# A change to a kernel

A Trainium2 kernel in Tile. Each change is traced through the code before it is run; then its result is given, and at the end why.

## The inputs

From the reference program:

~~~python
kernel_name = 'mk_gnn_preln_d1_gnn_r8_06bf6d'
_drawn_inputs = setup_inputs
def setup_inputs(seed: int=0):
    np.random.seed(seed)
    _w = jnp.asarray
    def _rec_inputs():
        import jax
        import jax.numpy as jnp
        _gk = jax.random.key(seed)
        x = -0.0003713 + 1 * jax.random.normal(jax.random.fold_in(_gk, 1), (12500, 256), jnp.float32)
        _s = jax.random.randint(jax.random.fold_in(_gk, 2), (100000,), 0, 12500, jnp.int32)
        _d = jax.random.randint(jax.random.fold_in(_gk, 3), (100000,), 0, 12500, jnp.int32)
        _loop = jnp.arange(12500, dtype=jnp.int32)
        src = jnp.concatenate([_s, _d, _loop])
        dst = jnp.concatenate([_d, _s, _loop])
        _o = jnp.argsort(dst, stable=True)
        src = src[_o]
        dst = dst[_o]
        edge_type_8 = jax.random.randint(jax.random.fold_in(_gk, 12), (212500,), 0, 8, jnp.int32)
        return (x, src, dst, edge_type_8)
    x, src, dst, edge_type_8 = _rec_inputs()
    def _L0_gnn_setup():
        import jax, jax.numpy as jnp
        import numpy as np
        N_NODES = 6250
        N_EDGES = 100000
        IN_FEAT = 256
        OUT_FEAT = 256
        NUM_RELS = 8
        ALPHA = 0.5
        key = jax.random.key(seed)
        k1, k2, k3, k4, k5, k6 = jax.random.split(key, 6)
        x = jax.random.normal(k1, (N_NODES, IN_FEAT), dtype=jnp.float32)
        edge_index = jax.random.randint(k2, (2, N_EDGES), 0, N_NODES, dtype=jnp.int64)
        edge_type = jax.random.randint(k3, (N_EDGES,), 0, NUM_RELS, dtype=jnp.int64)
        gain = float(np.sqrt(2.0))
        lim_w = gain * float(np.sqrt(6.0 / (IN_FEAT + OUT_FEAT)))
        weight = jax.random.uniform(k4, (NUM_RELS, IN_FEAT, OUT_FEAT), dtype=jnp.float32, minval=-lim_w, maxval=lim_w)
        loop_weight = jax.random.uniform(k5, (IN_FEAT, OUT_FEAT), dtype=jnp.float32, minval=-lim_w, maxval=lim_w)
        h_bias = jnp.zeros((OUT_FEAT,), dtype=jnp.float32)
        return {'edge_index': edge_index, 'x': x, 'edge_type': edge_type, 'weight': weight, 'h_bias': h_bias, 'loop_weight': loop_weight}
    _L0_gnn_all = _L0_gnn_setup()
    _L0_gnn_in = {k: v for k, v in _L0_gnn_all.items() if k in ('weight', 'h_bias', 'loop_weight')}
    del _L0_gnn_all
    return {'x': x, 'src': src, 'dst': dst, 'edge_type_8': edge_type_8, 'L0_gnn_weight': _L0_gnn_in['weight'], 'L0_gnn_h_bias': _L0_gnn_in['h_bias'], 'L0_gnn_loop_weight': _L0_gnn_in['loop_weight']}
def setup_inputs(seed=0):
    import zlib
    import numpy as np
    out = dict(_drawn_inputs(seed))
    spreads = {'L0_gnn_h_bias': (0.0, 0.31)}
    factors = {}
    for name, (base, spread) in spreads.items():
        noise = np.random.default_rng([zlib.crc32(name.encode()), seed]).standard_normal(out[name].shape)
        drawn = base * np.exp(spread * noise) if base else spread * noise
        out[name] = jnp.asarray(drawn.astype(out[name].dtype))
    for name, factor in factors.items():
        out[name] = (out[name] * factor).astype(out[name].dtype)
    return out
~~~

## The kernel

This version passes the check below. Parts that the changes do not touch are left out, as marked.

~~~python
import dataclasses
from contextlib import ExitStack
import concourse.bass as bass
import concourse.tile as tile
from concourse import mybir
from concourse.masks import make_identity, make_lower_triangular
from concourse._compat import with_exitstack
F32 = mybir.dt.float32
BF16 = mybir.dt.bfloat16
U8 = mybir.dt.uint8
I32 = mybir.dt.int32
AF = mybir.ActivationFunctionType
ALU = mybir.AluOpType
AX = mybir.AxisListType
PSUM = bass.MemoryType.PSUM
DRAM = bass.MemoryType.DRAM
SYNC_DEP = mybir.DependencyInfo(mybir.DependencyClass.Sync, mybir.DependencyReason.DATA)
DVE = mybir.EngineType.DVE
SP = mybir.EngineType.SP
ACT = mybir.EngineType.Activation
P = 128
EPS = 1e-5
# ... lines 23 to 29 stand in the diff
SHIFT = 7
LASTS = 22
PLACES = 32
TURNS = 256
NEAR = 8
WIN = 22
TAPER = 1
REACH = ((0, 13), (5, 17))
GROUP = 128
SLOTS = 6
CLEARED = 3
RING = GROUP * SLOTS
# ... lines 42 to 49 left out
CLOSE = 8
# ... lines 51 to 63 left out
PAIR = 2
# ... lines 65 to 70 left out
BATCH = 4
# ... lines 72 to 81 left out
ROOM = 5
SHARE = 1.15
OVERDUE = 24
REGS = 16
class Plan:
    def __init__(self, N, E):
        U = PAIR * P
        first = RAW * U
        self.parts = []
        if E > first:
            size = int((P * U - SPARE) * E / (E - N))
# ... lines 93 to 99 stand in the diff
        self.NT = NU * PAIR - (1 if self.EU <= P else 0)
        a = size / P if E > first else EDGES
        self.rate = N / E * a
# ... lines 103 to 109 stand in the diff
        self.starts = [0, *range(rest, N, GROUP)] if rest else list(range(0, N, GROUP))
        self.ends = self.starts[1:] + [N]
        self.NG = len(self.starts)
        self.last = [
            min([NU - 1, *(int((e + 2 - b) / a) + 1 for a, b in self.low)]) for e in self.ends]
        self.last[-1] = NU - 1
        self.first = [
            max(0, min(int((s - WIN - 2 - b) / a) for a, b in self.high) - 1) if s else 0
            for s in self.starts]
        self.blocks = [
            [k for k in range(1, NB)
# ... lines 121 to 128 stand in the diff
    E = src.shape[0]
    KC = D // P
    R = w.shape[2] // D
    with tc.tile_pool(name="gd", bufs=1, space=DRAM) as gd, \
            tc.tile_pool(name="gc", bufs=1) as gc, \
            tc.tile_pool(name="gs", bufs=1) as gs, \
            tc.tile_pool(name="gp", bufs=1, space=PSUM) as gp:
        hx = gd.tile([N * R, D], F32, name="hx")
        acc = gd.tile([N + P, D], F32, name="gacc")
        before = gc.tile([P, P], F32, name="before")
        make_lower_triangular(nc, before, val=1.0, diag=False)
        spare = gc.tile([P, 1], F32, name="spare")
        nc.gpsimd.iota(spare, pattern=[[0, 1]], base=N, channel_multiplier=1,
# ... lines 142 to 145 left out
        def at(a, start, n):
            return a[start : start + n] if isinstance(start, int) else a[bass.ds(start, n)]
        def nodes(d0, n):
            hr = gs.tile([P, D], F32, name="g_hr")
            nc.sync.dma_start(hr[:n], at(h32, d0, n))
            xr = gs.tile([P, D], F32, name="g_xr")
            nc.sync.dma_start(xr[:n], at(x, d0, n))
# ... lines 153 to 162 left out
            nc.sync.dma_start(at(acc, d0, n), xr[:n])
# ... lines 164 to 171 left out
            nc.sync.dma_start(
                at(hx.rearrange("(n r) d -> n r d", r=R), d0, n), hs[:n])
        def edges(e0, n):
            column = [[1, n], [1, 1]]
            c = {}
            for name, a in (("s", src), ("d", dst), ("t", etype)):
                i = gs.tile([P, 1], I32, name=f"g_{name}")
                nc.sync.dma_start(i[:n], at(a, e0, n).rearrange("(p q) -> p q", q=1))
# ... lines 180 to 182 left out
            nc.sync.dma_start(row[:n, :n], at(dst, e0, n).unsqueeze(0).to_broadcast([n, n]))
# ... lines 184 to 191 left out
            nc.vector.tensor_sub(away[:n], spare[:n], c["d"][:n])
# ... lines 193 to 209 left out
        for body, total in ((nodes, N), (edges, E)):
# ... lines 211 to 215 left out
        nc.sync.dma_start(out, acc[:N])
# ... lines 217 to 228 left out
):
    nc = tc.nc
    N, D = x.shape
    E = src.shape[0]
    R = weight.shape[0]
# ... lines 234 to 236 left out
    assert all(o + n <= WIN for o, n in REACH)
    assert KC * R * WIN <= 512
    plan = Plan(N, E)
    NT = plan.NT
    U = PAIR * P
    NU = plan.NU
    EU = plan.EU
    NB = plan.NB
    TB, SB = (R - 1).bit_length(), SHIFT
    assert R == 1 << TB and N << (TB + SB) < 1 << 24
    assert RAW <= P and RAW % REGS == 0 and WIDE - U < 1 << SB and BEFORE + EDGES < WIDE and PAIR * BEFORE <= WIDE - U
# ... lines 248 to 250 left out
    h32 = dram.tile([N, D], F32, name="h32")
    h32_bytes = h32.bitcast(U8).rearrange("n d -> (n d)").unsqueeze(0)
    const = ctx.enter_context(tc.tile_pool(name="const", bufs=1))
# ... lines 254 to 258 left out
    low = const.tile([P, NB], F32, name="low")
    high = const.tile([P, NB], F32, name="high")
    counts = const.tile([P, NB], F32, name="counts")
    line = const.tile([P, XG * GROUP], F32, name="line")
# ... lines 263 to 268 left out
    own = const.tile([P, 2], F32, name="own")
# ... lines 270 to 272 left out
    NK = -(-(N + plan.skew) // RING)
    wraps = const.tile([P, NK], F32, name="wraps")
    def row_of(u):
        return (0, u) if u < RAW else (1 + (u - RAW) // P, (u - RAW) % P)
    NARROWED = max(0, (row_of(NU - 1)[1] + 1 - TAPER) // PAIR * PAIR)
# ... lines 278 to 285 left out
    with ExitStack() as main:
# ... lines 287 to 292 left out
        small = main.enter_context(tc.tile_pool(name="small", bufs=4))
# ... lines 294 to 296 left out
        marks = main.enter_context(tc.tile_pool(name="marks", bufs=1))
        selves = main.enter_context(tc.tile_pool(name="selves", bufs=SLOTS + 1))
        types = main.enter_context(tc.tile_pool(name="types", bufs=2))
        ps_e = main.enter_context(tc.tile_pool(name="ps_e", bufs=1, space=PSUM))
        banks = [ps_e.tile([P, 512], F32, name=f"ps{i}") for i in range(BANKS)]
        ps_c = main.enter_context(tc.tile_pool(name="ps_c", bufs=1, space=PSUM))
        fixed = ps_c.tile([P, 512], F32, name="fixed")
        iota_f = fixed[:, :C]
        packed = fixed[:, C : C + WIDE].bitcast(I32)
        assert C + WIDE <= 512
        ps_d = main.enter_context(tc.tile_pool(name="ps_d", bufs=1, space=PSUM))
        pt = ps_d.tile([P, 512], F32, name="pt")
        ps_o = main.enter_context(tc.tile_pool(name="ps_o", bufs=1, space=PSUM))
# ... lines 310 to 316 stand in the diff
        landings = [tc.alloc_semaphore(f"landed{i}") for i in range(LANDINGS)]
        landed = {}
        state = {"h32": None}
        runs = {}
        def in_run(kind, i, last):
            name, count = runs.get(kind, (None, 0))
            key = f"{kind}{count}"
            if last:
                if name is not None:
                    tc.declare_fence(i.ins, group=key)
                runs[kind] = (None, count + 1)
# ... lines 328 to 335 left out
        def fill_in(b):
            nat = filled_in[b] = natural()
            nat["spans"] = small.tile([P, 2], I32, name="spans")
            if b == NB - 1:
                rows_ = plan.parts[b - 1][2]
                for name in "std":
                    nc.vector.memset(nat[name][(rows_ - 1) // 64 * 64 :], N if name == "d" else 0)
                nc.vector.memset(nat["spans"][:, 1:2], N)
        def load_indices(b):
# ... lines 345 to 347 left out
            if b == 0:
                for name, a in (("s", src), ("d", dst), ("t", etype)):
                    nc.sync.dma_start(nat[name][:, :U], bass.AP(
                        tensor=a.tensor, offset=a.offset, ap=[[U, P], [1, U]]))
                return nat
            start, stop, rows_ = plan.parts[b - 1]
            half = rows_ // 2
            tail = b == NB - 1
            back = stop - (rows_ - half) * EDGES - BEFORE
            for name, a, more in (("s", src, 0), ("d", dst, 1), ("t", etype, 0)):
                for r, n, begin in ((0, half, start - BEFORE), (half, rows_ - half - tail, back)):
                    nc.sync.dma_start(nat[name][r : r + n, : WIDE + more], bass.AP(
                        tensor=a.tensor, offset=a.offset + begin, ap=[[EDGES, n], [1, WIDE + more]]))
                if tail:
                    begin = stop - EDGES - BEFORE
                    nc.sync.dma_start(
                        nat[name][rows_ - 1 : rows_, : E - begin],
                        a[begin:E].rearrange("(p q) -> p q", p=1))
# ... lines 366 to 370 left out
        def turned(got, cols, to):
# ... lines 372 to 376 left out
            return [lambda: shared(
                turn, [(2, lambda: nc.vector.tensor_copy(to(), pt[:, :U]))], wait=SETTLE)]
        def work_tile(got, name, tag, dtype=F32):
            got[name] = ep.tile(
                [P, U if tag == 3 else WIDE], dtype, tag=f"work{tag}", name=name)
            return got[name]
        def core(got, name):
            return got[name][:, BEFORE : BEFORE + EDGES]
# ... lines 385 to 390 left out
        def compacted(got, bit, bits, n):
            def step(k):
# ... lines 393 to 397 left out
            return [lambda k=k: step(k) for k in range(bits)]
        def sources(b, got):
            if b == 0:
                def copy():
                    nc.vector.tensor_copy(work_tile(got, "sf", 2)[:, :U], got["s"][:, :U])
                return [copy, *turned(
                    got, "sf", lambda: gidx.setdefault(b, idx.tile([P, U], I32, name="gidx")))]
# ... lines 405 to 407 left out
            def layout():
                start, stop, n = plan.parts[b - 1]
# ... lines 410 to 413 left out
                nc.vector.tensor_scalar(
                    steps[:, v], rank, float(EDGES - U), float(-BEFORE), op0=ALU.mult, op1=ALU.add)
                nc.vector.scalar_tensor_tensor(
                    steps[:, v], later[:, v], float((U - EDGES) * n), steps[:, v],
                    op0=ALU.mult, op1=ALU.add)
                nc.vector.tensor_scalar(
                    own[:, v], rank, float(half - 1), float(stop - start - n * EDGES),
                    op0=ALU.is_equal, op1=ALU.mult)
                nc.vector.tensor_scalar(own[:, v], own[:, v], float(EDGES), None, op0=ALU.add)
                if n < P:
                    beyond = small.tile([P, 1], F32, name="beyond")
                    nc.vector.tensor_scalar(
                        beyond, rank, float(n), float(-EDGES - 1), op0=ALU.is_ge, op1=ALU.mult)
                    nc.vector.tensor_tensor(own[:, v], own[:, v], beyond, op=ALU.add)
            def spans():
                start, stop, n = plan.parts[b - 1]
# ... lines 430 to 438 left out
                nc.vector.tensor_scalar(
                    got["again"], apart, float(n * U - (stop - start)), middle[:, v],
# ... lines 441 to 457 left out
            def unpacks():
                nc.vector.tensor_single_scalar(
                    work_tile(got, "from", 5, I32)[:, :U], packed[:, :U], TB + SB,
                    op=ALU.logical_shift_right)
                nc.vector.tensor_scalar(
                    work_tile(got, "sf", 2)[:, :U], got["from"][:, :U], 0.0, float(N - 1),
                    op0=ALU.max, op1=ALU.min)
                nc.vector.tensor_single_scalar(
                    work_tile(got, "rest", 3, I32)[:, :U], packed[:, :U], (1 << (TB + SB)) - 1,
# ... lines 467 to 469 left out
            return [rises, *([layout] if fresh else []), spans, stays, shifts, codes, packs, *compacted(got, TB, SB, WIDE), unpacks,
                    *turned(got, "sf", lambda: gidx.setdefault(b, idx.tile([P, U], I32, name="gidx"))),
                    *kept_sources(b, got)]
        def last_edges(b, got):
            if b == 0:
                return []
            def selves_():
                nc.vector.tensor_tensor(
                    work_tile(got, "same", 5)[:, :EDGES], core(got, "s"), core(got, "d"),
                    op=ALU.is_equal)
            def ends():
                nc.vector.scalar_tensor_tensor(
                    work_tile(got, "end", 2)[:, :EDGES], core(got, "rise"), 1.0, got["same"][:, :EDGES],
                    op0=ALU.is_equal, op1=ALU.mult)
            def ours():
                got["ends"] = small.tile([P, 1], F32, name="number")
# ... lines 486 to 501 left out
                stops[b] = small.tile([P, 1], F32, name="ends")
                nc.vector.tensor_tensor(stops[b], firsts[b], got["ends"], op=ALU.add)
# ... lines 504 to 512 left out
            def begins():
                at = work_tile(got, "at", 0, I32)[:, :LASTS]
# ... lines 515 to 524 left out
        def columns(b, got):
# ... lines 526 to 528 left out
            def bases():
                if b == 0:
                    got["first"] = got["d"][:, 0:1]
                else:
# ... lines 533 to 535 left out
                    got["first"] = small.tile([P, 1], F32, name="first")
                    nc.vector.tensor_tensor(got["first"], up, got["from_"], op=ALU.add)
                got["base"] = small.tile([P, 1], F32, name="base")
                nc.vector.tensor_scalar(
                    got["base"], got["first"], low[:, b : b + 1], high[:, b : b + 1],
                    op0=ALU.max, op1=ALU.min)
            def plain():
                nc.vector.tensor_scalar(
                    work_tile(got, "col", 2)[:, :U], got["d"][:, :U], got["base"], None,
# ... lines 545 to 555 left out
            def plain_typed():
                nc.vector.scalar_tensor_tensor(
                    got["col"][:, :U], got["col"][:, :U], float(R), got["t"][:, :U],
# ... lines 559 to 564 left out
            def plain_sum():
                nc.vector.memset(counts[:, b : b + 1], 0.0)
                nc.vector.tensor_reduce(
                    counts[:RAW, b : b + 1], got["there"][:RAW, :U], AX.X, ALU.add)
            def offs():
                off = small.tile([P, 1], F32, name="off")
                nc.vector.tensor_tensor(off, got["from_"], got["base"], op=ALU.subtract)
                got["add"] = small.tile([P, PAIR], F32, name="add")
                for i, (_, o, _) in enumerate(halves):
# ... lines 574 to 577 left out
            def fits():
                fit = got["fit"] = small.tile([P, 1], F32, name="fit")
                nc.vector.scalar_tensor_tensor(
                    core(got, "stay"), line[:, :EDGES], got["own"], core(got, "stay"),
                    op0=ALU.is_lt, op1=ALU.mult, accum_out=fit)
                nc.vector.tensor_scalar(
                    fit, fit, got["ends"], got["own"], op0=ALU.add, op1=ALU.is_equal)
                far = small.tile([P, 4], F32, name="far")
                checks = [(got["again"], 0, U)]
                nc.vector.tensor_tensor(far[:, 0:1], got["first"], got["base"], op=ALU.subtract)
# ... lines 588 to 591 left out
                checks += [(far[:, i : i + 1], least, greatest) for i, least, greatest in (
                    (0, 0, WIN), (1, -NEAR, WIN), (2, 0, WIDE - U), (3, 0, WIDE - U))]
# ... lines 594 to 598 left out
            def there():
                nc.vector.tensor_scalar(
                    work_tile(got, "there", 1)[:, :U], line[:, :U], got["again"], None, op0=ALU.is_ge)
            def moved():
                work_tile(got, "col", 2)
                for i, (h, _, _) in enumerate(halves):
                    nc.vector.tensor_scalar(
                        got["col"][:, h], got["rest"][:, h], got["add"][:, i : i + 1], 0.0,
                        op0=ALU.add, op1=ALU.max)
            def to():
                for i, (h, _, n) in enumerate(halves):
# ... lines 610 to 614 left out
            def final():
                nc.vector.tensor_tensor(
                    got["col"][:, :U], got["col"][:, :U], got["there"][:, :U], op=ALU.mult)
            def valid():
                got["valid"] = small.tile([P, 1], F32, name="valid")
                nc.vector.scalar_tensor_tensor(
                    got["there"][:, :U], got["col"][:, :U], 0.0, got["there"][:, :U],
                    op0=ALU.is_gt, op1=ALU.mult, accum_out=got["valid"])
            def all_():
                nc.vector.scalar_tensor_tensor(
                    got["valid"], got["ends"], float(LASTS), got["valid"], op0=ALU.min, op1=ALU.add)
                nc.vector.tensor_tensor(
                    counts[:, b : b + 1], got["valid"], got["fit"], op=ALU.mult)
            if b == 0:
                return [
                    *kept_sources(b, got), bases, plain, plain_from, plain_to, plain_typed, plain_final, plain_sum, *turned(
                        got, "col", lambda: col.setdefault(b, cols.tile([P, U], F32, name="cols")))]
            return [bases, offs, fits, there, moved, to, final, valid, all_,
                    *turned(got, "col", lambda: col.setdefault(b, cols.tile([P, U], F32, name="cols")))]
# ... lines 634 to 653 left out
        def verdict(got):
# ... lines 655 to 659 left out
            def differs():
                nc.vector.tensor_scalar(flag, pt[0:1, 0:1], float(E), None, op0=ALU.not_equal)
# ... lines 662 to 666 left out
        done = {"norm": 0, "weights": False, "late": [], "tile": None, "free": 0, "step": False}
        def shared(first, then, ready=lambda: True, wait=0):
            if done["tile"] is None:
                first()
# ... lines 671 to 673 left out
            jobs.append((first, list(then), ready, done["tile"] + wait, done["step"]))
        def advance(t):
            if active:
                at, f, _ = active[0]
                if t is None and writes:
                    writes.pop(0)[2]()
                elif (t is None or at <= t) and not writes:
                    active.pop(0)
                    f()
                    if not active:
                        done["free"] = done["tile"] + ROOM
                return
            for k, (first, then, ready, at, of_step) in enumerate(jobs):
                if ready() and (t is None or max(at, done["free"]) <= t):
                    jobs.pop(k)
                    first()
                    active.extend((done["tile"] + d, f, of_step) for d, f in then)
                    return
        def step():
            while held():
                advance(None)
            done["step"] = True
            background.pop(0)[1]()
            done["step"] = False
        def held():
            return any(j[-1] for j in active) or any(j[-1] for j in jobs)
        def prepare(b):
# ... lines 701 to 706 stand in the diff
            k = min(XG, (N - d) // P)
            pieces += [(d, k, P)] if k else []
            if (N - d) // P < XG and (N - d) % P:
                pieces.append((d + k * P, 1, N - d - k * P))
        def rows_of(a, i):
            d, k, n = pieces[i]
            return a[d : d + k * n].rearrange("(k p) d -> p k d", p=n)
        bunch = []
        def moments(rows_, n, then, begun=None):
            if not bunch:
                bunch.append(small.tile([P, 2 * BATCH, 6], F32, name="stats") if begun is None else begun)
# ... lines 718 to 721 left out
            for row in rows_:
# ... lines 723 to 725 left out
                bunch.append(([row], n, None))
            bunch.append(([], n, then))
        def moments_by_scalar(stats, rows_, first):
            n = len(rows_)
            slots = stats[:, first : first + n, :]
            nc.vector.memset(slots, 0.0)
            for k, row in enumerate(rows_):
                nc.scalar.activation(
                    unused, row, AF.Identity, scale=1.0 / D, accum_out=slots[:, k, 1:2])
            for k, row in enumerate(rows_):
# ... lines 736 to 739 left out
        def close():
            if not bunch:
                return []
            stats, parts = bunch[0], bunch[1:]
            bunch.clear()
            rows_ = [(row, n) for r, n, _ in parts for row in r]
# ... lines 746 to 758 left out
            def after():
# ... lines 760 to 762 left out
                for j, (row, n) in enumerate(rows_):
                    nc.scalar.activation(
                        row, row, AF.Relu, bias=shift[:n, j : j + 1], scale=rstd[:n, j : j + 1])
                for _, _, then in parts:
# ... lines 767 to 770 left out
        def load_rows(i):
            if i < len(pieces):
                _, k, n = pieces[i]
                j = i % STAGED - ROWS
                if j < 0:
                    xts[i] = rowp.tile([P, XG, D], F32, tag="rows", name="xt")
                else:
                    xts[i] = w.rearrange("p c (a k d) -> p (c a) k d", k=XG, d=D)[:, j, :, :]
                nc.sync.dma_start(xts[i][:n, :k, :], rows_of(x, i))
        def norm_rows(i):
            d, k, n = pieces[i]
            xt = xts.pop(i)
            def rest():
# ... lines 784 to 786 left out
            moments([xt[:n, j, :] for j in range(k)], n, rest)
# ... lines 788 to 795 left out
        def filled(t):
            _, half, _ = place_of(t)
            return min(P, EU - half * P) if t // PAIR == NU - 1 and NB > 1 else P
        def single_rows(t):
            return ((t == NT - 1 or in_turn(t) and t + 2 * NEAR < NT)
                    and state["h32"] is not None and t // QUAD * QUAD >= state["h32"] + LATE + AHEAD)
        def begin_fetch(t):
# ... lines 803 to 805 left out
            for r, n, name in SOURCES:
                engine = SP if name == "SP" else ACT
                fetches[engine].append((
                    done["tile"] + HOLD,
                    lambda r=r, n=n, engine=engine: load_sources(t, r, n, engine)))
        def gather(t):
# ... lines 812 to 819 left out
            if single_rows(t) and t not in fetched and t - done["tile"] >= FAR:
# ... lines 821 to 823 left out
            at = i * P + u
            n = filled(t)
            of = direct[:, i : i + 1] if t < PAIR else gidx[b][:, at : at + 1]
# ... lines 827 to 837 left out
        def goal(t):
            lead = max(NEXT, AHEAD - max(0, t - NARROW) // SLOPE)
            lead = min(lead, max(CLOSE, (NT - t) // ENDING))
            return min(t + lead + 1, STARTED + STEEP * (t // PAIR * PAIR))
        def load_sources(t, r0, count, engine):
            b, _, u = place_of(t)
            _, vals = nc.values_load_multi_w_load_instructions(
                single[b][u : u + 1, r0 : r0 + count], engines=[engine],
                min_val=0, max_val=(N - 1) * D * 4,
# ... lines 847 to 849 left out
            def fetch_row(i, v):
# ... lines 851 to 855 left out
                if i == 0 and k >= COUNTERS:
                    tc.add_manual_dep(
                        j.ins, summed[k - COUNTERS], SYNC_DEP, reason="counter is at rest")
            for i, v in reversed(list(enumerate(vals))):
                fetches[engine].insert(0, (0, lambda i=i, v=v: fetch_row(i, v)))
        def fetch(n):
            for list_ in fetches.values():
                for _ in range(n):
                    if list_ and list_[0][0] <= done["tile"]:
# ... lines 865 to 882 left out
        def load_offsets(u0):
            n = min(REGS, NU - u0)
            b, q = row_of(u0)
            _, vals = nc.values_load_multi_w_load_instructions(
                place[b][0:1, q : q + n], engines=[DVE], min_val=0, max_val=RING - 1,
                skip_runtime_bounds_check_because="clamped to the ring where it is computed")
            for i, v in enumerate(vals):
                offsets[u0 + i] = v
        def edge_sums(t):
# ... lines 892 to 898 left out
            first, width = (R * n for n in reach_of(t))
            end = t == NT - 1 or i == PAIR - 1
            free = added.get(t // PAIR - BANKS)
# ... lines 902 to 910 left out
            for c in range(KC):
                j = nc.tensor.matmul(
                    ps[:, c, first : first + width], m[:used, c * P : (c + 1) * P], o[:used, :width],
# ... lines 914 to 931 left out
        def add_sums(u, ps):
            empty = []
            for g in range(1, plan.NG):
                if plan.first[g] == u:
                    while plan.first[g] and (g, "slot") not in zeroed:
                        advance(None)
                    empty += [zeroed.pop(k) for k in [k for k in zeroed if k[0] == g]]
            at = offsets.pop(u)
            ps = ps.rearrange("p c (d r) -> p c r d", r=R)
            for c in [slice(0, KC)] if u < NU - 1 else [slice(c, c + 1) for c in range(KC)]:
                a = acc[:, c, :, bass.ds(at, WIN)]
# ... lines 943 to 945 left out
                added[u] = added[u, c.start] = i.ins
                for j in empty:
                    tc.add_manual_dep(i.ins, j.name, SYNC_DEP, reason="columns are empty")
        def slot(g):
            return (plan.starts[g] + plan.skew) % RING, plan.ends[g] - plan.starts[g]
        def clear(g):
# ... lines 952 to 954 left out
            zeroed[g, "slot"] = i.ins
        def turn_nodes(g, pool):
            n = plan.ends[g] - plan.starts[g]
            pst = pt[:, : KC * P].rearrange("p (c d) -> p c d", c=KC)
            def turn():
                rows_ = got["h", g // XG][:, g % XG, :]
# ... lines 961 to 967 left out
        def begin(g):
            s0, n = slot(g)
            q = g // XG
            o = plan.starts[g] - plan.starts[XG * q]
            turn, keep, pst = turn_nodes(g, selves)
            def own(r):
                of = typed[q][:, o : o + n].unsqueeze(1).to_broadcast([P, KC, n])
                i = nc.vector.scalar_tensor_tensor(
                    acc[:, :, r, s0 : s0 + n], of, float(r + 1), pst[:, :, :n],
                    op0=ALU.is_equal, op1=ALU.mult)
                in_run("own", i, r == R - 1)
                if r == R - 1:
                    zeroed[g, "slot"] = i.ins
            def write():
# ... lines 982 to 988 stand in the diff
            for k, b in enumerate(plan.blocks[q]):
                m = marks.tile([P, 2, XG * GROUP], BF16, tag=f"mark{k}", name="mark")
                for i, edge in enumerate((firsts[b], stops[b])):
                    in_run("marks", nc.vector.tensor_scalar(
                        m[:, i, :], line, edge, float(-plan.starts[XG * q]),
                        op0=ALU.subtract, op1=ALU.is_ge), b == plan.blocks[q][-1] and i == 1)
                marked[q].append((b, m))
        def find_types(q):
            def find():
                parts = [(b, m, i) for b, m in marked.pop(q) for i in range(2)]
                for b, m, i in parts:
                    in_run("types", nc.tensor.matmul(
                        pt[: PLACES + LASTS], loops[b][:, i, :], m[:, i, :],
                        start=(b, m, i) == parts[0], stop=(b, m, i) == parts[-1]),
                        (b, m, i) == parts[-1])
            def kinds_of():
                of = marks.tile([P, 2, XG * GROUP], BF16, tag="mark0", name="of")
                nc.vector.tensor_tensor(
                    of[:LASTS, 0, :].rearrange("p (h n) -> p h n", n=TURNS),
                    pt[PLACES : PLACES + LASTS, :].rearrange("p (h n) -> p h n", n=TURNS),
                    line[PLACES : PLACES + LASTS, :TURNS].unsqueeze(1).to_broadcast(
                        [LASTS, XG * GROUP // TURNS, TURNS]), op=ALU.is_equal)
                nc.vector.tensor_tensor(
                    of[:LASTS, 1, :], of[:LASTS, 0, :], pt[:LASTS, :], op=ALU.mult)
                marked[q] = of[:LASTS, 1, :]
            shared(find, [(2, kinds_of)])
            def spread():
                nc.tensor.matmul(pt, ones_b[:LASTS], marked.pop(q), start=True, stop=True)
            def types_of():
                typed[q] = types.tile([P, XG * GROUP], BF16, name="types")
                nc.vector.tensor_copy(typed[q], pt)
            shared(spread, [(1, types_of)], lambda: q in marked, wait=SETTLE)
        got = {}
        def shorts(q):
            return int(plan.ends[XG * q] - plan.starts[XG * q] < P)
        def load_groups(name, table, q):
            if XG * q >= plan.NG:
                return
            groups = list(range(XG * q, min(plan.NG, XG * (q + 1))))
            rows_ = got[name, q] = rowp.tile([P, XG, D], F32, tag="rows", name=f"{name}r")
            short = shorts(q)
            for g in groups[:short]:
                n = plan.ends[g] - plan.starts[g]
                nc.sync.dma_start(rows_[:n, g % XG, :], table[plan.starts[g] : plan.ends[g]])
            if groups[short:]:
                nc.sync.dma_start(
                    rows_[:, short : len(groups), :],
                    table[plan.starts[groups[short]] : plan.ends[groups[-1]]].rearrange(
                        "(k p) d -> p k d", p=P))
        def group_ahead(g):
            q, k = divmod(g, XG)
            def load(q):
                load_groups("x", x, q)
                if q < plan.typed:
                    load_groups("h", h32, q)
# ... lines 1044 to 1050 stand in the diff
                work.append((0.4, turned_nodes))
            if k == XG - 2:
                work.append((0.0, lambda: load(q + 1)))
            return work
        def wrap(g):
            i = nc.vector.tensor_add(
                acc[:, :, :, 0:WIN], acc[:, :, :, 0:WIN], acc[:, :, :, RING : RING + WIN])
            tc.add_manual_dep(i.ins, added[plan.last[g - 1]].name, SYNC_DEP, reason="sums complete")
            nc.vector.memset(acc[:, :, :, RING : RING + WIN], 0.0)
        def behind(i):
            tc.add_manual_dep(i.ins, latest["unit"], SYNC_DEP, reason="behind the last edges")
        def group_work(g):
            d0 = plan.starts[g]
            s0, n = slot(g)
            first_dep = set()
            final = plan.NG - 1 if plan.NG > SLOTS + 1 else None
            def biased(g):
                q, k = divmod(g, XG)
                n = plan.ends[g] - plan.starts[g]
                rows_ = got["x", q]
                nc.vector.tensor_add(rows_[:n, k, :], rows_[:n, k, :], outs[g % 2][:n, 1, :])
            def product(r, c, g=g):
                n = plan.ends[g] - plan.starts[g]
                if (r, c) == (R, 0):
                    while g == final and final - 2 not in finished:
                        late.pop(0)[1]()
                    got["out", g] = outs[g % 2][:, 0, :]
                if r == R:
                    while ("self", g) not in got:
                        advance(None)
# ... lines 1081 to 1087 left out
                if (r, c) == (R, 0) and g < 2:
                    tc.add_manual_dep(i.ins, done["bias"], SYNC_DEP, reason="one engine at a time")
                if r < R and c not in first_dep:
                    first_dep.update(range(KC) if g != final else [c])
                    of = added[plan.last[g]] if g != final else added[plan.last[g], c]
                    tc.add_manual_dep(i.ins, of.name, SYNC_DEP, reason="sums complete")
            def finish():
                finished.add(g)
                q, k = divmod(g, XG)
# ... lines 1097 to 1100 left out
                if final is not None and g != final and done["tile"] >= NT - HELD:
                    alone = rows_[:n, k, :]
                    stores.append((NT, lambda: nc.sync.dma_start(out[d0 : d0 + n], alone)))
                elif XG * (q + 2) >= plan.NG:
                    alone = rows_[:n, k, :]
                    stores.append((done["tile"] + STORE, lambda: nc.sync.dma_start(out[d0 : d0 + n], alone)))
                elif n < P:
                    nc.sync.dma_start(out[d0 : d0 + n], rows_[:n, k, :])
                elif k == XG - 1:
                    first = plan.starts[XG * q + shorts(q)]
                    to, of = out[first : d0 + n].rearrange("(k p) d -> p k d", p=P), rows_[:, shorts(q) :, :]
                    stores.append((done["tile"] + STORE, lambda: nc.sync.dma_start(to, of)))
                b = g + SLOTS
                q, k = divmod(b, XG)
                if b == XG * plan.typed:
# ... lines 1116 to 1124 stand in the diff
                        load_groups("h", h32, q + 1)
                    if k == XG - 2 and q >= plan.typed:
                        mark(q + 1)
                    if k == XG - 1 and q >= plan.typed:
                        find_types(q + 1)
            def last():
                done["late"].append((done["tile"] + REST, finish))
            def sooner(g):
                return final is not None and g > final - LOOPS
            if sooner(g + PAIR) and g + PAIR <= final:
                ended = finish
                def finish():
                    ended()
                    now = done["tile"]
                    for c in range(KC):
                        queue.append((now, now, 0.55, lambda c=c: product(R, c, g + PAIR)))
            work = []
            for r in ([] if sooner(g) else [R]) + list(range(R)):
                for c in range(KC):
                    work.append((0.55, lambda r=r, c=c: product(r, c)))
            if g == final:
                work = [(0.55, lambda r=r, c=c: product(r, c)) for c in range(KC) for r in range(R)]
            work.append((0.0, last))
            if final is not None and g == final - 1:
                work.append((0.0, lambda: biased(final)))
            return work
        with tc.manual_schedule():
            load = prepare(0)
            direct = const.tile([P, PAIR], I32, name="direct")
            with nc.allow_non_contiguous_dma(reason="one unit's indices, a column a tile"):
                nc.scalar.dma_start(direct, src[:U].rearrange("(i p) -> p i", p=P))
# ... lines 1156 to 1159 left out
            iota_i = marks.tile([P, XG * GROUP], I32, tag="mark0", name="iota_i")
            nc.gpsimd.iota(iota_i, pattern=[[1, XG * GROUP]], base=0, channel_multiplier=0)
            tid = small.tile([P, NB], I32, name="tid")
            nc.gpsimd.iota(tid[:, 0:1], pattern=[[0, 1]], base=0, channel_multiplier=1)
            nc.gpsimd.iota(tid[:, 1:], pattern=[[P, NB - 1]], base=RAW, channel_multiplier=1)
# ... lines 1165 to 1178 left out
            for bound, lines in ((low, plan.low), (high, plan.high)):
                whole = small.tile([P, NB], I32, name="whole")
                f = small.tile([P, NB], F32, name="bound_f")
                nc.vector.tensor_scalar(f, tid, *lines[0], op0=ALU.mult, op1=ALU.add)
                for a, b in lines[1:]:
# ... lines 1184 to 1186 left out
                nc.vector.tensor_scalar(
                    whole, f, 0.0, float(max(0, N - WIN)), op0=ALU.max, op1=ALU.min)
# ... lines 1189 to 1197 left out
            for i, (o, n) in enumerate(REACH):
# ... lines 1199 to 1213 left out
            for g in range(min(CLEARED, plan.NG)):
                clear(g)
            background += [(4 * (g - CLEARED), lambda g=g: clear(g))
                           for g in range(CLEARED, min(SLOTS, plan.NG))]
            def load_weights():
                bias_in = got["bias"] = rowp.tile([P, XG, D], F32, tag="rows", name="biasr")[:, 0, :]
# ... lines 1220 to 1226 left out
            def scale_weights():
                for o in outs:
                    i = nc.vector.tensor_copy(o[:, 1, :], got["bias"])
                done["bias"] = i.ins.name
# ... lines 1231 to 1233 left out
                done["weights"] = True
            def norms_end(t):
                state["h32"] = t + AHEAD
                load_weights()
                background.append((t + 6, scale_weights))
                background.sort(key=lambda a: a[0])
            def blocks_ahead(t):
                for b in range(1, NB):
                    if b == NB - 1 > 1 and t == PAIR * (RAW + P * (b - 1)) - PREP - SOONER:
                        fill_in(b)
                    if t == max(0, PAIR * (RAW + P * (b - 1)) - PREP):
                        for k, f in enumerate(prepare(b) if b > 1 else ahead):
                            if b > 1 or k:
                                background.append((t + ((LOADED if b > 1 else EARLY) + k if k else 0), f))
# ... lines 1248 to 1251 left out
            def batch(t, n=BATCH):
                done["scaled"] = t + n
# ... lines 1254 to 1263 left out
            def issue(t):
# ... lines 1265 to 1268 left out
                while queue and (budget > 0 and t >= queue[0][0] or t >= queue[0][1]):
# ... lines 1270 to 1274 left out
            late = done["late"]
            next_group = 0
            load_offsets(0)
            done["norm"] = FIRST
            for t in range(0, 2 * BATCH, BATCH):
                after += batch(t)
                while len(after) > 1:
# ... lines 1282 to 1284 left out
            for t in range(NT):
                done["tile"] = t
                if t + FAR >= gathered and single_rows(t + FAR):
                    begin_fetch(t + FAR)
                while gathered < min(NT, goal(t)):
                    gather(gathered)
                    gathered += 1
                while t < NT - HELD and stores and stores[0][0] <= t:
# ... lines 1293 to 1299 left out
                if t % BATCH == BATCH - 1:
                    if done["norm"] < len(pieces):
                        after = batch(t + 1 + BATCH)
                    elif done["scaled"] <= t + 1 + 2 * BATCH:
                        after = batch(done["scaled"], 2 * BATCH)
                        after.append(lambda t=done["scaled"]: begin_batch(t))
                elif done["norm"] < len(pieces):
                    for i in range(1 if NT > 400 else 20):
                        if done["norm"] < len(pieces):
                            norm_rows(done["norm"])
                            done["norm"] += 1
                            if t % BATCH % 2 or NT <= 400 or done["norm"] == len(pieces):
                                after += close()
                    if NT <= 400:
                        for f in after:
                            f()
                        after = []
                    if done["norm"] == len(pieces):
                        for f in after:
                            f()
                        after = []
                        norms_end(t)
# ... lines 1322 to 1329 stand in the diff
                    credit -= 0.83
                advance(t)
                while writes and credit > 0:
                    _, cost, f = writes.pop(0)
                    credit -= cost
                    f()
                if active:
                    advance(t)
                if not active:
                    advance(t)
                while (background and background[0][0] <= t and not held()
                       and (credit > 0 or background[0][0] <= t - OVERDUE)):
                    step()
# ... lines 1343 to 1345 left out
                if t % PAIR == PAIR - 1 or t == NT - 1:
                    waiting.append((t // PAIR, ps))
                while waiting and (len(waiting) > LAG or t >= NT - SOON * PAIR):
                    u, ps = waiting.pop(0)
                    add_sums(u, ps)
                    while (next_group < plan.NG and plan.last[next_group] <= u
                           and (done["weights"] or (NT <= 400 and done["norm"] == len(pieces)))):
                        g = next_group
                        while background and NT <= 400:
                            step()
                        until = PAIR * (plan.first[g + SLOTS] - 3) - REST if g + SLOTS < plan.NG else NT - 1
                        ready = t + max(0, min(DELAY, NT - 1 - t - 2 * DELAY))
                        if g >= plan.NG - SOON:
                            ready = t + (g < plan.NG - 1)
                        until = max(ready, min(until, ready + int(GROUP / plan.rate * PAIR)))
                        if g >= plan.NG - SOON:
                            until = min(until, ready + DELAY)
                        if g + 1 < plan.NG and (g + 1) % SLOTS == 0:
# ... lines 1364 to 1366 left out
                        if g + 1 < plan.NG:
                            work[-8:-8] = group_ahead(g + 1)
                        for c, f in work:
                            queue.append((ready, until, c, f))
# ... lines 1371 to 1373 left out
            while background:
                step()
            while held():
                advance(None)
            while stores:
                behind(stores.pop(0)[1]())
            state["general"] = nc.values_load(flag[0:1, 0:1], min_val=0, max_val=1)
            while queue or late:
# ... lines 1382 to 1385 left out
                while stores:
# ... lines 1387 to 1390 left out
def kernel(**inputs):
# ... lines 1392 to 1398 left out
    for name in _INS:
        a = _np.ascontiguousarray(inputs[name])
        arrays[f"in_{name}_dram"] = a
        args.append(nc.dram_tensor(f"in_{name}_dram", a.shape, _mybir.dt.from_np(a.dtype), kind="ExternalInput").ap())
    shape = tuple(inputs["x"].shape)
    args.append(nc.dram_tensor("out_0_dram", shape, _mybir.dt.float32, kind="ExternalOutput").ap())
# ... lines 1405 to 1408 left out
~~~

## The check

Each version is built for the chip and then run in the instruction-level simulator with its race detector on. The run must end, and the outputs must be finite and agree with the reference within bounds. A version can fail by a data race, a semaphore race, a deadlock, NaN or inf, wrong values, a read of memory that it has not written, or a refusal by the build. The simulator fills memory that was never written with NaN and refuses most reads of bytes that still belong to an earlier tile. Tile gives a tile its slot at its first write; tiles of one tag take their slots in the order in which the code first writes them, while other ready work may be reordered; a deadlock over slots is found when the kernel is built.

## Change 1, to the kernel above

~~~diff
--- before.py
+++ after.py
@@ -23,7 +23,7 @@
 ALPHA = 0.5
 XG = 4
 EDGES = 272
-RAW = 80
+RAW = 64
 SPARE = 42
 BEFORE = 32
 WIDE = 336
@@ -93,7 +93,9 @@
             whole = -(-(E - first) // size) - 1
             self.parts = [(first + k * size, first + (k + 1) * size, P) for k in range(whole)]
             at = first + whole * size
-            self.parts.append((at, E, -(-int((E - at) * (E - N) / E + SPARE) // U)))
+            rest, spare = (E - at) * (E - N) / E, SPARE * ((E - at) / size) ** 0.5
+            self.parts.append((at, E, -(-int(rest + spare) // U)))
+            assert spare - 1 <= self.parts[-1][2] * U - rest <= U - spare
         self.NU = NU = RAW + sum(n for _, _, n in self.parts) if E > first else -(-E // U)
         self.EU = U if E > first else E - (NU - 1) * U
         self.NB = NB = 1 + len(self.parts)
@@ -103,7 +105,8 @@
         s = 6.5 * (E / 4) ** 0.5 + EDGES
         lines = [(U, 0), (a, first - RAW * a)]
         last = (1.05 * a, 1.05 * (first - RAW * a) - 0.05 * E - 0.8 * EDGES + s)
-        self.low = [(a * N / E, (b - s) * N / E) for a, b in [*lines, last]]
+        begin = (0.95 * a, 0.95 * (first - RAW * a) - 0.8 * EDGES + s)
+        self.low = [(a * N / E, (b - s) * N / E) for a, b in [*lines, last, begin]]
         self.high = [(a * N / E, (b + s) * N / E) for a, b in lines]
         rest = N % GROUP if N > GROUP else 0
         self.skew = GROUP - rest if rest else 0
@@ -121,8 +124,11 @@
              if max(a * (RAW + P * (k - 1)) + b for a, b in self.low) <= e + NEAR
              and max(a * min(NU - 1, RAW + P * k - 1) + b for a, b in self.high) + WIN + LASTS + 2 >= s]
             for s, e in zip(self.starts[::XG], self.starts[XG::XG] + [N])]
-        self.typed = min([q for q, b in enumerate(self.blocks) if b], default=len(self.blocks))
-        assert XG * self.typed >= SLOTS
+        reach = max(a * RAW + b for a, b in self.low)
+        self.own = min([g for g, e in enumerate(self.ends) if reach <= e + NEAR], default=self.NG)
+        self.typed = -(-self.own // XG)
+        assert self.own >= SLOTS or self.NG <= SLOTS
+        assert not any(self.blocks[: self.own // XG])
 def general_path(tc, x, src, dst, etype, bias, out, h32, w, wl, ident):
     nc = tc.nc
     N, D = x.shape
@@ -310,7 +316,7 @@
         outs = [ps_o.tile([P, 2, D], F32, name=f"po{i}") for i in range(2)]
         msg, oh, offsets, kind = {}, {}, {}, {}
         firsts, stops, loops, marked, typed, gidx, col = {}, {}, {}, {}, {}, {}, {}
-        added, zeroed, listed, finished = {}, {}, set(), set()
+        added, zeroed, listed, finished, sought = {}, {}, set(), set(), set()
         single, fetches, stores = {}, {SP: [], ACT: []}, []
         counters = [tc.alloc_semaphore(f"rows{i}") for i in range(COUNTERS)]
         fetched, summed = {}, {}
@@ -701,6 +707,7 @@
             got = {}
             return [
                 lambda: got.update(load_indices(b)), *sources(b, got), *last_edges(b, got),
+                *([begin_mixed] if b == 1 and plan.own < XG * plan.typed else []),
                 *columns(b, got), *places(b, got), *(verdict(got) if b == NB - 1 else [])]
         pieces = []
         for d in range(0, N, XG * P):
@@ -982,7 +989,16 @@
                 for r in range(R):
                     writes.append((g, 0.42, lambda r=r: own(r)))
             shared(turn, [(2, write), (2, keep)], lambda: q in typed)
+        def begin_mixed():
+            done["step"] = False
+            mark(plan.typed - 1)
+            find_types(plan.typed - 1)
+            for g in range(plan.own, XG * plan.typed):
+                begin(g)
         def mark(q):
+            while q - 1 >= 0 and q - 1 in sought and q - 1 not in typed:
+                advance(None)
+            sought.add(q)
             while any(b not in listed for b in plan.blocks[q]):
                 step()
             marked[q] = []
@@ -1044,7 +1060,7 @@
             work = []
             if g == 0:
                 work.append((0.0, lambda: load(0)))
-            if q < plan.typed:
+            if g < plan.own:
                 def turned_nodes():
                     turn, keep, _ = turn_nodes(g, early)
                     shared(turn, [(2, keep)])
@@ -1116,9 +1132,9 @@
                     mark(q)
                     find_types(q)
                 if b < plan.NG:
-                    if q < plan.typed:
+                    if b < plan.own:
                         clear(b)
-                    else:
+                    elif q >= plan.typed:
                         begin(b)
                 if q + 1 >= plan.typed and XG * (q + 1) < plan.NG:
                     if k == max(XG // 4, SLOTS - XG * q):
@@ -1322,8 +1338,8 @@
                 if t % QUAD == 2 and t + LEAD + QUAD - 2 < NT:
                     onehots(t + LEAD + QUAD - 2)
                     credit -= 0.89
-                if t % (PAIR * REGS) == 0 and t // PAIR + REGS < NU:
-                    load_offsets(t // PAIR + REGS)
+                if (t + CLOSE) % (PAIR * REGS) == 0 and t // PAIR + CLOSE // 2 < NU:
+                    load_offsets(t // PAIR + CLOSE // 2)
                 ps = edge_sums(t)
                 while late and late[0][0] <= t:
                     late.pop(0)[1]()
~~~

### Trace

1. Hunks in order.
- Constants: `RAW` 80 → 64. This moves `first`, every block's rows, `row_of`, `counts[:RAW]` and the preparation times.
- `Plan.parts`: the last block's row count uses a scaled spare, and an assertion is added.
- `self.low`: a fourth line, `begin`. It feeds `last`, `blocks`, the `low` tile and the clamp in `bases`.
- `typed` is now derived from a new per-group `own`, with two assertions.
- `sought`, a new set.
- `prepare`: `begin_mixed` becomes an extra piece for b == 1.
- `begin_mixed` and a wait in `mark`: tags `mark0..`, `types`, `selves`, PSUM `pt`, an `acc` slot.
- `group_ahead` and `finish`: tests by group instead of by quartet.
- `load_offsets` comes 8 tiles ahead instead of 32: DVE registers and `place[b]`.

2. Plan sizes. N = 12500 and E = 212500. `first` = 64·256 = 16384 and `size` = int(32726·1.0625) = 34771. 196116/34771 = 5.64, so `whole` = 5 and `at` = 190239. The remainder is 22261 edges: `rest` = 20951.5 and `spare` = 42·0.800 = 33.6. int(20985.1)/256 rounds up to 82 rows. The assertion reads 32.6 <= 20992 − 20951.5 = 40.5 <= 222.4 and holds. NU = 64 + 640 + 82 = 786, NT = 1572, NB = 7. `RAW % REGS` = 0 holds.

3. Does the last block's load leave its tile or the arrays? `rows_` = 82, half = 41, `back` = 212500 − 41·272 − 32 = 201316. The second run has n = 40 rows and its last element for `d` is before 201316 + 39·272 + 337 = 212261, under E. The tail row is 81 and starts at 212196, with 304 elements. The memset starts at partition 81 // 64 · 64 = 64 and covers that row's rest. Bounds and first writes close.

4. Is the new low line too high? s = 1770.2 and a = 271.648. In edges, before N/E, the lines are 256u − 1770, 271.648u − 2771.7, 1.05·271.648u − 11894 and 258.07u − 1169. At u = 64 the new line gives 15347 against a true start near 16384, a margin of 1037 edges. The spread of a cumulative degree there is about 124, so 8 sigma. At u = 0 the margin is 1169; at u = 118 it meets the old line, at 1770. At u = 785 the `last` line gives about 212012 against a true start of 212228. A misfit would reach the `fit` checks, whose result is multiplied into `counts` and tested by `verdict`. Closed.

5. Groups. N % 128 = 84, so starts are 0, 84, 212, ... and skew = 44, NG = 98. `reach` = 15347/17 = 902.8. Group 6 ends at 852, and 860 < 902.8. Group 7 ends at 980, and 988 passes. So `own` = 7 and `typed` = 2. 7 >= 6 holds, and `blocks[:1]` holds only `blocks[0]`, whose limit 476 is below 902.8. `blocks[1]` is [1]: the low line for block 2 begins near node 2905.

6. Who prepares group 7's slot? `finish` of group 1 reaches b = 7, which fails both `b < plan.own` and `q >= plan.typed`. Only `begin_mixed` calls `begin(7)`. Groups 0 to 6 are cleared, 8 onward begun by `finish`. No group is left out or done twice.

7. What does group 7 hold? Its nodes 852 to 979 lie partly in raw units, whose self-loops remain ordinary edges since `last_edges(0)` returns []. Block 1's marks give such nodes no type, so `is_equal` with r + 1 writes zero there. Nodes whose loops were removed get their product. Zeros and loops both land by overwrite, so the slot is initialised. The self tile comes from `keep` in `selves`, and group 7's product waits on `("self", g)`. `group_ahead(7)` no longer makes an `early` tile. At `finish(g)` six later groups are live at most, under 7 slots.

8. Can `begin(7)` overwrite live data? Group 7 sits at (852+44) % 768 = 128, the slot of group 1. No printed line makes `begin_mixed` wait for `finished` to hold 1, so its place in program order matters. `last[1]` is the minimum with the new line: int((214·17+1169)/258.07)+1 = 19. `first[7]` = 47, so group 1's `until` is at most 88 − REST. The slot is needed at `add_sums(47)`, from about t = 95 plus the lag.

9. When does `begin_mixed` run? It follows `load`, 7 source steps, 10 compaction steps, `unpacks`, a turn and `last_edges`: near the thirtieth piece. Fourteen follow before `place[1]` must exist. `place[1]` is read by `load_offsets(64)` at t = 120. PREP, EARLY, REST and DELAY are left out, so the exact tile cannot be set down. If the pieces end shortly before 120, `begin_mixed` falls roughly between 75 and 100, near the window of step 8. Its writes come later still, after find, spread and turn with SETTLE. This remains an open risk, not a finding.

10. Could `add_sums(47)` spin? It calls `advance(None)` until `(7, "slot")` is in `zeroed`. Once `begin_mixed` has queued jobs, that drains find, `kinds_of`, spread, `types_of`, turn, then `writes`, because an active `keep` keeps the branch alive. If `begin_mixed` had not run, the loop would never end, since `advance` does not call `step`. Same open timing.

11. Re-entry. `step` drains `held()` before popping, so earlier `of_step` jobs are complete. `begin_mixed` sets `done["step"] = False`, so its own jobs do not count as held and later pieces are not blocked. `mark(1)` finds block 1 in `listed` if `last_edges` put it there (that line is left out); otherwise it steps on.

12. Tag `mark0` with one slot: `mark(2)` at b = 8, in group 2's finish, waits while 1 is in `sought` and not in `typed`. So m(1), of(1), m(2), of(2) are written in order, and each earlier tile's reader is emitted first. The reverse, `mark(2)` first, needs group 2 to finish before `begin_mixed`; group 2's limit is near 104 − REST, later than group 1's.

13. Does group 7's turn find `got["h", 1]`? `group_ahead(2)` loads quartet 1 (1 < typed), and it is queued inside group 1's work, before group 1's `last`. A `begin(7)` after group 1's finish therefore finds it.

14. `load_offsets`: t = 24 loads 16, t = 56 loads 32, t = 120 loads 64 = row (1, 0), t = 1560 loads 784 with n = 2. Unit 16 is added from t = 33, so the values precede `offsets.pop(u)`. Chunks never straddle blocks, because 64 and 128 are multiples of 16. Fewer registers are live than with 32 ahead. For b >= 2, preparation starts at a fixed distance before the block and the read is 24 tiles later relative to it, so slack grows.

15. Weighing. Sizes, bounds, slots and ordering of tags close. The riskiest access is `own` writing group 1's ring slot for group 7. What closes it is only schedule: group 1's `until` before `first[7]`, and `begin_mixed` late in block 1's pieces. Nothing printed contradicts that order, and the move to 8 tiles ahead fits pieces ending shortly before t = 120. The forecast is a pass, with a spin at build or an overwritten slot as the alternatives.

Verdict before the run: it passes the check (chance of passing: 64 in 100).

### Result

The version passed the check.

## Why change 1 passed

A near version deadlocked:

~~~text
DeadlockException: Deadlock detected!
Tile of_2158 (needed by I-2159, InstTensorTensor from kernel.py::1021) is waiting for a slot of tag 'mark0' of pool 'marks' (bufs=1); all of that tag's slots are held by mark_2137.
If the tiles on a line above must be live at the same time, raise bufs= for their tag or give some of them another tag.
  line 1420, in kernel: with _tile.TileContext(nc) as tc:
~~~

From that version to this one:

~~~diff
--- before.py
+++ after.py
@@ -317,5 +317,5 @@
         msg, oh, offsets, kind = {}, {}, {}, {}
         firsts, stops, loops, marked, typed, gidx, col = {}, {}, {}, {}, {}, {}, {}
-        added, zeroed, listed, finished = {}, {}, set(), set()
+        added, zeroed, listed, finished, sought = {}, {}, set(), set(), set()
         single, fetches, stores = {}, {SP: [], ACT: []}, []
         counters = [tc.alloc_semaphore(f"rows{i}") for i in range(COUNTERS)]
@@ -997,6 +997,7 @@
                 begin(g)
         def mark(q):
-            while marked:
+            while q - 1 >= 0 and q - 1 in sought and q - 1 not in typed:
                 advance(None)
+            sought.add(q)
             while any(b not in listed for b in plan.blocks[q]):
                 step()
@@ -1338,5 +1339,5 @@
                     onehots(t + LEAD + QUAD - 2)
                     credit -= 0.89
-                if (t + PAIR * CLOSE) % (PAIR * REGS) == PAIR * CLOSE // 2 and t // PAIR + CLOSE // 2 < NU:
+                if (t + CLOSE) % (PAIR * REGS) == 0 and t // PAIR + CLOSE // 2 < NU:
                     load_offsets(t // PAIR + CLOSE // 2)
                 ps = edge_sums(t)
~~~

The weakest place is tag `mark0` of `marks`, which has one slot. `mark` takes it for `m`, and `kinds_of` later takes it for `of`. Two quartets now overlap: `begin_mixed` starts quartet 1, while group 2's `finish` calls `mark(2)`. The first writes must come as m(1), of(1), m(2), of(2).

The near version waited with `while marked:`. `find` does `marked.pop(q)`, and `marked[q]` returns only in `kinds_of`, queued for two tiles later. In that gap `marked` is empty, so the next `mark` could write its `m` first. The message fits this: `of_2158` waits for `mark0`, held by `mark_2137`. Likely these are of(1) and m(2); the message does not name quartets. The holder's reader is the next `find`, whose matmul overwrites `pt`, and `kinds_of` must read `pt` before that. Neither can go first.

The passing loop tests `q - 1 in sought and q - 1 not in typed`. `typed[q]` is set in `types_of`, queued after `spread`, which reads `of`, so the gap is covered. The `sought` term stops an endless wait when the earlier quartet was never marked. The other line that differs, the condition before `load_offsets`, selects the same tiles in both versions, those with t % 32 = 24. The rule, tiles of one tag taking slots in write order, comes from the check's text; the cycle comes from the code and the message.

On a chip. No chip run of this version is shown, and a pass in the simulator leaves that open.

The trace in hindsight. The forecast was right. Step 12 decided it: it gave the order m(1), of(1), m(2), of(2) and quoted the wait on `sought` and `typed`, though step 15 ranked the ring slot as the riskiest place instead.

Step 9 is false: "10 compaction steps". The call is `compacted(got, TB, SB, WIDE)`, the third parameter is `bits`, and `range(bits)` with SB = SHIFT = 7 gives 7 steps. Its "thirtieth piece" counts three compaction steps too many, and its list leaves out `kept_sources`, which `sources` also returns; the exact place cannot be counted from the printed lines. Step 8's "at most 88 − REST" leaves out the outer `max(ready, ...)`, so that bound holds only if `ready` is no later.

Steps 8, 9 and 10 rested on left-out PREP, EARLY, REST and DELAY. For the tested inputs the pass settles that `begin(7)` neither spoils group 1's sums nor comes too late for `add_sums(47)`.

To carry over. When a second producer chain starts using a one-slot tag, check that its guard stays true from the first tile's write until the chain's last tile has its reader emitted. A dictionary that is popped and refilled midway leaves a gap.
